# Per-image dynamic 7x7 depthwise convolution followed by a Fourier-domain mixing layer

A Trainium2 kernel in raw Bass, and a series of changes to it. Each change is traced through the code, then its result is given.

`layer0` overlaps two batches: in each pass of 32 steps between the first and the last, the engines convolve batch `b` and prepare filters for batch `b + 1`. SP loads image steps into the four-slot ring `xs`, DVE shifts copies, Pool expands band weights into `ws`, PE accumulates into the two banks of `conv_ps`, and ACT adds `cbias` into the two-slot `stage` for storing to `y_out`. The preparation work is spread over the steps by the tables `PE_AT`, `DVE_AT`, `XP_AT` and `BORDER_AT`. Counting semaphores such as `step_done`, `evacuated`, `expanded` and `xp_stored` order the engines, each against a total that grows by a fixed amount per batch. `forward`, `mix` and `backward` then transform, mix and add back 128 of the channels.

## The inputs

The reference program's inputs, by name, type and shape:

~~~text
x: float32 [16, 512, 64, 64]
L0_conv_K_w: float32 [49, 512]
L0_conv_K_b: float32 [49]
L0_conv_conv0_w: float32 [512, 512]
L0_conv_conv0_b: float32 [512]
L0_conv_ln_w: float32 [512, 7, 7]
L0_conv_ln_b: float32 [512, 7, 7]
L0_conv_conv1_w: float32 [512, 512]
L0_conv_conv1_b: float32 [512]
L1_conv_weights1: float32 [64, 64, 64, 64]
L1_conv_weights2: float32 [64, 64, 64, 64]
~~~

## The kernel

This version passes the check below. Parts that the changes do not touch are left out, as marked.

~~~python
import numpy as np
from contextlib import ExitStack
import concourse.bass as bass
from concourse import mybir
from concourse.alu_op_type import AluOpType as ALU
F32 = mybir.dt.float32
ACT = mybir.ActivationFunctionType
AX = mybir.AxisListType
P = 128
B, C, H, W = 16, 512, 64, 64
HW = H * W
K = 7
TAPS = K * K
PAD = K // 2
T = C // P
GN_EPS = 1e-5
LN_EPS = 1e-5
GN_CH = 16
EROWS = 8
KBLK = H // EROWS + 1
WP = W + 2 * PAD
ERUN = KBLK * WP
XCH = EROWS * ERUN
COPIES = 4
LOADED = 2
QCH = P // (COPIES * EROWS)
QUADS = P // (QCH * EROWS)
SLOTS = QCH * QUADS
G = C // SLOTS
JQ = 2
BAND = 3 * EROWS - 1
BROW = COPIES * BAND * JQ
WIN = 2 * EROWS * JQ
XR = 4
WR = 4
GH = G // 2
TK = 64
HALF = HW // 2
NB = 512
PE_AT = {0: ["mean"], 1: ["var"], 3: ["logit_bias", "logits0"], 4: ["logits1", "logits2"],
         5: ["logits3"], 6: ["peer_max"], 8: ["total"],
         18: ["taps"], 19: ["conv0"], 20: ["ln_mean"], 21: ["ln_var"], 23: ["conv1"], 24: ["bias_fold"]}
for _n in range(9):
    PE_AT.setdefault(9 + _n, [])[:0] = ([f"gather{2 * _n}"] + ([f"gather{2 * _n + 1}"] if _n < 8 else []))
DVE_AT = {0: ["group_mean"], 1: ["group_var"], 2: ["group_rstd"], 3: ["logit_bias", "logits0"],
          4: ["logits1", "logits2"], 5: ["logits3", "logit_max"], 6: ["peer_max"],
          17: ["normalise"], 18: ["taps"], 19: ["conv0"], 20: ["ln_mean"], 21: ["ln_var"], 22: ["ln_relu"],
          23: ["conv1"]}
for _n in range(8):
    DVE_AT[9 + _n] = ["total"] * (_n == 0) + [f"turned{2 * _n}", f"turned{2 * _n + 1}"]
STATS_AT = 24
XP_AT = {1 + 2 * u: u for u in range(2 * T)}
EXP_AT = 7
ROOT_AT, LN_ROOT_AT = 1, 21
BORDER_AT = {4 + 2 * u: u for u in range(2 * T)}
IMAGE_AT = 18
BAND_AT = 25
BANDS_IN = 27
AHEAD = 2
EXPAND_AHEAD = 3
ETURN_AT = [9, 11, 13, 15]
def layer0(nc, x_in, y_out, xpad, band, kw_t, k_b, c0_t, c0_b, c1_t, c1_b, ln_w, ln_b, consts, batches):
    with ExitStack() as ctx:
        def sb(name, shape):
            return ctx.enter_context(nc.sbuf_tensor(name, shape, F32))
        def sem(name):
            return ctx.enter_context(nc.semaphore(name))
        xt = sb("xt", [P, T, HW])
        xp = sb("xp", [P, EROWS, KBLK, WP])
        z = sb("z", [P, HALF])
        e_t = sb("e_t", [P, 2, NB])
# ... lines 72 to 115 left out
        ch_mask = sb("ch_mask", [P, QCH])
        stage = sb("stage", [P, 2, 2, NB])
        def bank(name):
            return ctx.enter_context(nc.psum_tensor(name, [P, NB], F32))
# ... lines 120 to 125 left out
        mean_ps, var_ps = small_ps[:, 0:T], small_ps[:, T:2 * T]
        zb_ps, peer_ps, tot_ps = small_ps[:, 8:9], small_ps[:, 10:11], small_ps[:, 12:13]
        lnm_ps, lnv_ps = small_ps[:, 14:15], small_ps[:, 16:17]
        fil_ps = small_ps[:, 32:32 + T * TAPS].rearrange("p (t k) -> p t k", t=T)
        fil2_ps = small_ps[:, 256:256 + T * TAPS].rearrange("p (t k) -> p t k", t=T)
        consts_in = sem("consts_in")
        x_in_s = [sem(f"x_loaded{t}") for t in range(T)]
        x_padded = sem("x_padded")
        pads_set = sem("pads_set")
        xp_stored = [sem("xp_stored0"), sem("xp_stored1")]
        band_stored = sem("band_stored")
        bands_in = [sem("bands_in0"), sem("bands_in1")]
        expanded = sem("expanded")
        xs_in = [sem(f"xs_in{i}") for i in range(XR)]
        xs_clear = sem("xs_clear")
        shifted = sem("shifted")
        step_done = sem("step_done")
        evacuated = sem("evacuated")
        stored = [sem("stored0"), sem("stored1")]
        passed = sem("passed")
        pool_passed = sem("pool_passed")
        sp_passed = sem("sp_passed")
        dve_step = sem("dve_step")
        act_root = sem("act_root")
# ... lines 150 to 171 left out
        NCONST = 16 * 17
        RIMS = 7
        block = ctx.enter_context(nc.Block())
        def over_batches(eng, body, peeled=1):
            body(None)
            if batches > peeled:
                with eng.Fori(0, batches - peeled) as b:
                    body(b)
            for b in range(max(batches - peeled, 0), batches):
                body(b)
        def plan(b):
            if b is None:
                return False, 0
            if isinstance(b, int) and b == batches - 1:
                return True, None
            return True, b + 1
        @block.sync
        def _(sp):
            for dst, src in ((kw, kw_t), (kb2, k_b), (c0, c0_t), (c1, c1_t), (c0b, c0_b), (c1b, c1_b),
# ... lines 191 to 193 left out
                             (ch_mask, consts["ch_mask"])):
                sp.dma_start(dst[:], src).then_inc(consts_in, 16)
            sp.wait_ge(xs_clear, 1)
            def load_bands(b, h):
                if not (isinstance(b, int) and b == 0):
                    sp.wait_ge(expanded, b * (2 * G) - 2 * G + 2 * GH * (h + 1) + 2)
                    sp.sem_inc(sp_passed, 1)
                sp.wait_ge(band_stored, b * (16 * T) + 16 * T)
                sp.sem_inc(sp_passed, 1)
                for j in range(COPIES):
                    for ch in range(QCH):
                        off = (GH * h * SLOTS + ch) * BROW + j * BAND * JQ
                        row = band[b, off:off + WIN]
                        src = bass.AP(row.tensor, row.offset, [[JQ, EROWS], [QCH * BROW, GH * QUADS], [1, WIN]])
                        p0 = (j * QCH + ch) * EROWS
                        sp.dma_start(bands[p0:p0 + EROWS, GH * QUADS * h:GH * QUADS * (h + 1), :], src
                                     ).then_inc(bands_in[h], 16)
            def load_step(b, g):
                sp.wait_ge(step_done, b * G + g + 1)
                img = xpad[b, g * SLOTS * XCH:(g + 1) * SLOTS * XCH].rearrange("(q p w) -> p q w", q=QUADS, w=ERUN)
                for j in range(LOADED):
                    sp.dma_start(xs[32 * j:32 * j + 32, g % XR, :, 0:ERUN - j], img[:, :, j:ERUN]).then_inc(xs_in[g % XR], 16)
            def store_steps(b, g):
                sp.wait_ge(evacuated, b * G + g + 1 + 2)
                sp.sem_inc(sp_passed, 1)
                s = (g // 2) % 2
                img = y_out[b].rearrange("(s g) (k e) w -> e s g k w", g=G, e=EROWS)
                for e in range(EROWS):
                    sp.dma_start(img[e, :, g - 1:g + 1], stage[e::EROWS, s].rearrange("p g (k w) -> p g k w", w=W)
                                 ).then_inc(stored[s], 16)
            def first_steps(b, g):
                if g == 0:
                    for half in range(2):
                        sp.wait_ge(xp_stored[half], b * (16 * T) + 16 * T)
                load_step(b, g)
            def batch(b, last):
                for g in range(G):
                    if g + XR < G:
                        load_step(b, g + XR)
                    elif not last:
                        first_steps(b + 1, g + XR - G)
                    if g == 2:
                        load_bands(b, 1)
                    if g == BANDS_IN and not last:
                        load_bands(b + 1, 0)
                    if g % 2:
                        store_steps(b, g)
            load_bands(0, 0)
            for g in range(XR):
                first_steps(0, g)
            with sp.Fori(0, batches - 1) as b:
                batch(b, False)
            batch(batches - 1, True)
        @block.gpsimd
        def _(pool):
            nc.gpsimd.memset(xs[:], 0.0).then_inc(xs_clear, 1)
            nc.gpsimd.memset(bandw[:], 0.0).then_inc(xs_clear, 1)
            def load_image(b, u):
                t, part = u // 2, slice(HALF * (u % 2), HALF * (u % 2) + HALF)
                pool.dma_start(xt[:, t, part], x_in[b, t * P:(t + 1) * P].rearrange("c h w -> c (h w)")[:, part]
                               ).then_inc(x_in_s[t], 16)
            def expand(b, g):
                if g % GH == 0:
                    pool.wait_ge(bands_in[g // GH], b * (16 * COPIES * QCH) + 16 * COPIES * QCH)
                pool.wait_ge(step_done, b * G + g + 1 + XR - WR)
                for s in range(2):
                    lo = (1 - s) * EROWS * JQ
                    win = bands[:, QUADS * g:QUADS * (g + 1), lo:lo + WIN // 2]
                    nc.gpsimd.tensor_tensor(ws[:, g % WR, :, s], win.unsqueeze(2).broadcast_to([P, QUADS, QCH, WIN // 2]),
                                            ch_mask[:].unsqueeze(1).unsqueeze(3).broadcast_to([P, QUADS, QCH, WIN // 2]),
                                            ALU.mult).then_inc(expanded, 1)
            def border(b, u):
                t, half = divmod(u, 2)
                pool.wait_ge(s_kws, b + 1)
                if u >= 2:
                    pool.wait_ge(xp_stored[half], b * (16 * T) + 16 * t)
                pool.sem_inc(pool_passed, 1)
                lo = 4 * half
                rims = [xp[:, lo:lo + 4, :, 0:PAD], xp[:, lo:lo + 4, :, WP - PAD:WP]]
                if half == 0:
                    rims += [xp[:, 0:4, KBLK - 1, PAD:WP - PAD]]
                else:
                    rims += [xp[:, EROWS - PAD:EROWS, 0, PAD:WP - PAD], xp[:, 4:EROWS - PAD, KBLK - 1, PAD:WP - PAD]]
                for rim in rims:
                    nc.gpsimd.tensor_scalar(rim, rim, 0.0, mean[:, t:t + 1], ALU.mult, ALU.add).then_inc(pads_set, 1)
                pool.wait_ge(x_padded, b * (2 * T) + u + 1)
                pool.wait_ge(pads_set, b * (RIMS * T) + RIMS * t + (RIMS if half else 3) + 1)
                dst = xpad[b].rearrange("(g s h w) -> h s g w", g=G, s=SLOTS, h=2)[half, 4 * t:4 * t + 4]
                pool.dma_start(dst, xp[:, lo:lo + 4].rearrange("p e k w -> p (e k w)")).then_inc(xp_stored[half], 16)
            def prep_at(b, g):
                if g in BORDER_AT:
                    border(b, BORDER_AT[g])
                if IMAGE_AT <= g < IMAGE_AT + 2 * T and not (isinstance(b, int) and b == batches - 1):
                    if g == IMAGE_AT:
                        pool.wait_ge(pe_step["xturn"], 32 * b + 32)
                        pool.wait_ge(x_padded, b * (2 * T) + 2 * T)
                    load_image(b + 1, g - IMAGE_AT)
                if g == BAND_AT:
                    pool.wait_ge(s_band, b + 1)
                    for t in range(T):
                        dst = band[b].rearrange("(g s w) -> s g w", g=G, s=SLOTS)[4 * t:4 * t + 4]
                        pool.dma_start(dst, bandw[:, t].rearrange("p j u q -> p (j u q)")).then_inc(band_stored, 16)
            def body(b):
                conv, a = plan(b)
                for g in range(G):
                    if conv and g + EXPAND_AHEAD < G:
                        expand(b, g + EXPAND_AHEAD)
                    elif a is not None and g + EXPAND_AHEAD >= G:
                        expand(a, g + EXPAND_AHEAD - G)
                    if a is not None:
                        prep_at(a, g)
            pool.sem_inc(expanded, 2)
            nc.gpsimd.memset(xp[:], 0.0).then_inc(pads_set, 1)
            pool.wait_ge(pads_set, 1)
            for u in range(2 * T):
                load_image(0, u)
            over_batches(pool, body, peeled=2)
        @block.scalar
        def _(act):
            act.wait_ge(consts_in, NCONST)
            act.sem_inc(evacuated, 2)
            for s in range(2):
                act.sem_inc(stored[s], 16)
            def pad_copy(b, u):
                t, half = divmod(u, 2)
                act.wait_ge(x_in_s[t], b * 32 + 32)
                if u >= 2 or not (isinstance(b, int) and b == 0):
                    act.wait_ge(xp_stored[half], b * (16 * T) + 16 * t)
                src = xt[:, t, :].rearrange("p (k h w) -> p h k w", h=EROWS, w=W)
                for lo, hi, k in ((0, 4, 0),) if half == 0 else ((4, EROWS - PAD, 0), (EROWS - PAD, EROWS, 1)):
                    rows = src[:, 0:EROWS - PAD] if k == 0 else src[:, EROWS - PAD:EROWS]
                    rows = rows[:, ::-1][:, lo - (EROWS - PAD) * k:hi - (EROWS - PAD) * k]
                    ins = nc.scalar.copy(xp[:, lo:hi, k:k + KBLK - 1, PAD:PAD + W], rows)
                ins.then_inc(x_padded, 1)
            def evacuate(b, g):
                s = (g // 2) % 2
                act.wait_ge(step_done, b * G + g + 1 + XR)
                if g == 0:
                    act.wait_ge(pe_step["cbias"], b + 1)
                    act.wait_ge(evacuated, b * G + 2)
                    nc.scalar.copy(cbias[:], bias_ps[:, 0:G]).then_inc(cbias_set, 1)
                    act.wait_ge(cbias_set, b + 1)
                if g % 2 == 0:
                    act.wait_ge(stored[s], b * (16 * EROWS * G // 4) + 16 * EROWS * (g // 4) + 16)
                nc.scalar.activation(stage[:, s, g % 2, :], conv_ps[g % 2][:], ACT.Identity,
                                     bias=cbias[:, g:g + 1]).then_inc(evacuated, 1)
            def prep_at(b, g):
                if g in XP_AT:
                    pad_copy(b, XP_AT[g])
                if g == ROOT_AT:
                    act.wait_ge(s_var, b + 1)
                    nc.scalar.activation(root[:], var[:], ACT.Sqrt).then_inc(act_root, 1)
                if g == EXP_AT:
                    act.wait_ge(s_nzmax, b + 1)
                    nc.scalar.activation(z[:], z[:], ACT.Exp, bias=nzmax[:, 0:1], accum_out=esum[:, 0:1]).then_inc(act_exp, 1)
                if g in ETURN_AT:
                    r = ETURN_AT.index(g)
                    act.wait_ge(pe_step["eturn"], 4 * b + r + 1)
                    if r >= 2:
                        act.wait_ge(pe_step["taps"], b * 16 + 4 * (r - 1))
                    nc.scalar.copy(e_t[:, r % 2, :], eturn_ps[:]).then_inc(act_eturn, 1)
                if g == LN_ROOT_AT:
                    act.wait_ge(s_lnvar, b + 1)
                    nc.scalar.activation(ln_s[:, 3:4], ln_s[:, 2:3], ACT.Sqrt).then_inc(act_root, 1)
            def body(b):
                conv, a = plan(b)
                for g in range(G):
                    if conv:
                        evacuate(b, g)
                    if a is not None:
                        prep_at(a, g)
            over_batches(act, body)
            for s in range(2):
                act.wait_ge(stored[s], batches * 16 * EROWS * G // 4 + 16)
        @block.vector
        def _(dve):
# ... lines 370 to 374 left out
            def done(ins):
                ins.then_inc(dve_step, 1)
                n[0] += 1
            def settle():
                dve.wait_ge(dve_step, base[0] + n[0])
            def shift(b, g):
                half = LOADED * QCH * EROWS
                dve.wait_ge(xs_in[g % XR], b * (16 * LOADED * G // XR) + 16 * LOADED * (g // XR + 1))
                v.tensor_copy(xs[half:2 * half, g % XR, :, 0:ERUN - LOADED], xs[0:half, g % XR, :, LOADED:ERUN]
                              ).then_inc(shifted, 1)
            def stats_of(b, i):
                t, k = divmod(i, HW // NB)
                if k == 0:
                    dve.wait_ge(x_in_s[t], b * 32 + 32)
                done(v.bn_stats(stats[:, t, k, :], xt[:, t, k * NB:(k + 1) * NB]))
            def stats_end(b):
                settle()
                dve.sem_inc(passed, 1)
                for t in range(T):
                    done(v.bn_aggr(mv[:, t, :], stats[:, t].rearrange("p i s -> p (i s)")))
                settle()
                dve.sem_inc(s_stat, 1)
            def group_mean(b):
                dve.wait_ge(pe_step["mean"], b + 1)
                dve.wait_ge(pads_set, RIMS * T * b + 1)
                done(v.tensor_copy(mean[:], mean_ps))
                settle()
                done(v.tensor_tensor(dev[:], mv[:, :, 0], mean[:], ALU.subtract))
                settle()
                done(v.tensor_tensor(dev[:], dev[:], dev[:], ALU.mult))
                settle()
                v.tensor_tensor(dev[:], dev[:], mv[:, :, 1], ALU.add).then_inc(s_dev, 1)
            def group_var(b):
                dve.wait_ge(pe_step["var"], b + 1)
                v.tensor_scalar(var[:], var_ps, GN_EPS, None, ALU.add).then_inc(s_var, 1)
            def group_rstd(b):
                dve.wait_ge(act_root, 2 * b + 1)
# ... lines 412 to 426 left out
            def logit_bias(b):
                dve.wait_ge(pe_step["zbias"], b + 1)
                done(v.tensor_tensor(zbias[:], kb2[:], zb_ps, ALU.subtract))
                settle()
            def logits(b, i):
                dve.wait_ge(pe_step["logits"], 4 * b + i + 1)
                v.tensor_scalar(z[:, i * NB:(i + 1) * NB], turn_ps[i % 2][:], zbias[:, 0:1], None, ALU.add).then_inc(s_z, 1)
            def logit_max(b):
                dve.wait_ge(s_z, 4 * b + 4)
                v.tensor_reduce(zmax[:], z[:], AX.X, ALU.max).then_inc(s_zmax, 1)
            def peer_max(b):
                dve.wait_ge(pe_step["peer"], b + 1)
                done(v.tensor_tensor(nzmax[:], zmax[:], peer_ps, ALU.max))
                settle()
                v.tensor_scalar(nzmax[:], nzmax[:], -1.0, None, ALU.mult).then_inc(s_nzmax, 1)
            def total(b):
                dve.wait_ge(pe_step["total"], b + 1)
                v.reciprocal(rsum[:], tot_ps).then_inc(s_rsum, 1)
            def turned(b, k):
# ... lines 446 to 450 left out
            def normalise(b):
                dve.wait_ge(pe_step["taps"], 16 * b + 16)
                dve.wait_ge(s_rsum, b + 1)
                v.tensor_scalar(taps_n[:], taps_ps[:], rsum[:, 0:1], None, ALU.mult).then_inc(s_tapsn, 1)
            def taps(b):
                dve.wait_ge(pe_step["fold"], b + 1)
# ... lines 457 to 478 left out
            def ln_var(b):
                dve.wait_ge(pe_step["lnv"], b + 1)
                v.tensor_scalar(ln_s[:, 2:3], lnv_ps, LN_EPS, None, ALU.add).then_inc(s_lnvar, 1)
            def ln_relu(b):
                dve.wait_ge(act_root, 2 * b + 2)
# ... lines 484 to 499 left out
                settle()
                v.tensor_scalar(fil0[:], fil0[:], 0.0, None, ALU.max).then_inc(s_relu, 1)
            def conv1(b):
                dve.wait_ge(pe_step["conv1"], b + 1)
# ... lines 504 to 533 left out
            def body(b):
                conv, a = plan(b)
                if a is None:
                    more = False
                else:
                    more = not (isinstance(a, int) and a == batches - 1)
                    n[0], base[0] = 0, a * DVE_STEPS + chunks + T
                for g in range(G):
                    if conv and g + AHEAD < G:
                        shift(b, g + AHEAD)
                    elif a is not None and g + AHEAD >= G:
                        shift(a, g + AHEAD - G)
                    if a is not None:
                        for name in DVE_AT.get(g, ()):
                            pieces[name](a)
                    if more and g >= STATS_AT:
                        for i in range(per_step):
                            stats_of(a + 1, per_step * (g - STATS_AT) + i)
                        if g == G - 1:
                            stats_end(a + 1)
                if more:
                    assert n[0] == DVE_STEPS, n
            for i in range(chunks):
                stats_of(0, i)
            stats_end(0)
            over_batches(dve, body, peeled=2)
        @block.tensor
        def _(pe):
            mm = nc.tensor.matmul
            pe.wait_ge(consts_in, NCONST)
            pe.sem_inc(step_done, XR)
            def conv_step(b, g, s):
                if s == 0:
                    pe.wait_ge(shifted, b * G + g + 1)
                    pe.wait_ge(expanded, b * (2 * G) + 2 * g + 2 + 2)
                    pe.wait_ge(evacuated, b * G + g + 1)
                out = conv_ps[g % 2]
                for jq in range(JQ):
                    for q in range(QUADS):
                        lhs = ws[:, g % WR, q, s].rearrange("p c (e q) -> p (c e) q", q=JQ)[:, :, jq]
                        rhs = xs[:, g % XR, q, :].rearrange("p (k w) -> p k w", w=WP)[
                            :, s:s + KBLK - 1, COPIES * jq:COPIES * jq + W]
                        ins = mm(out[32 * q:32 * q + 32, :], lhs, rhs, start=s == 0 and jq == 0, stop=s == 1 and jq == JQ - 1)
                if s == 1:
                    ins.then_inc(step_done, 1)
            def mean_(b):
                pe.wait_ge(s_stat, b + 1)
                mm(mean_ps, group_avg[:], mv[:, :, 0], start=True, stop=True).then_inc(pe_step["mean"], 1)
            def var_(b):
                pe.wait_ge(s_dev, b + 1)
                mm(var_ps, group_avg[:], dev[:], start=True, stop=True).then_inc(pe_step["var"], 1)
            def logit_bias(b):
                pe.wait_ge(s_kws, b + 1)
                for h in range(2):
                    for t in range(T):
                        ins = mm(zb_ps[TK * h:TK * h + TK], kws[:, t, :], mean[:, t:t + 1], start=t == 0, stop=t == T - 1)
                ins.then_inc(pe_step["zbias"], 1)
            def logits(b, i):
                if i >= 2:
                    pe.wait_ge(s_z, 4 * b + i - 1)
                else:
                    pe.wait_ge(s_xt, 32 * b)
                for t in range(T):
# ... lines 597 to 599 left out
                ins.then_inc(pe_step["logits"], 1)
            def peer_max(b):
                pe.wait_ge(s_zmax, b + 1)
                mm(peer_ps, peer[:], zmax[:], start=True, stop=True).then_inc(pe_step["peer"], 1)
            def total(b):
                pe.wait_ge(act_exp, b + 1)
                mm(tot_ps, both[:], esum[:], start=True, stop=True).then_inc(pe_step["total"], 1)
            def gather(b, i):
                if i < 16 and i % 4 == 0:
# ... lines 609 to 634 left out
            def taps(b):
# ... lines 636 to 639 left out
                ins.then_inc(pe_step["fold"], 1)
            def dense(b, weights, src, dst, ready, signal):
                pe.wait_ge(ready, b + 1)
                for o in range(T):
# ... lines 644 to 646 left out
            def ln_mean(b):
                pe.wait_ge(s_fmv, b + 1)
                mm(lnm_ps, all_avg[:], fmv[:, 0:1], start=True, stop=True).then_inc(pe_step["lnm"], 1)
            def ln_var(b):
                pe.wait_ge(s_lndev, b + 1)
                mm(lnv_ps, all_avg[:], ln_s[:, 1:2], start=True, stop=True).then_inc(pe_step["lnv"], 1)
            def bias_fold(b):
                pe.wait_ge(s_fmask, b + 1)
                if not (isinstance(b, int) and b == 0):
                    pe.wait_ge(cbias_set, b)
                for t in range(T):
                    ins = mm(bias_ps[:, 0:G], slot_sel[:, t, :], fmask[:, t, :], start=t == 0, stop=t == T - 1)
                ins.then_inc(pe_step["cbias"], 1)
            steps = {"mean": mean_, "var": var_, "logit_bias": logit_bias, "peer_max": peer_max, "total": total,
                     "taps": taps, "ln_mean": ln_mean, "ln_var": ln_var, "bias_fold": bias_fold,
                     "conv0": lambda b: dense(b, c0, fil, fil2_ps, s_fil, pe_step["conv0"]),
                     "conv1": lambda b: dense(b, c1, fil0, fil_ps, s_relu, pe_step["conv1"])}
            for i in range(4):
                steps[f"logits{i}"] = lambda b, i=i: logits(b, i)
            for i in range(17):
                steps[f"gather{i}"] = lambda b, i=i: gather(b, i)
            def body(b):
                conv, a = plan(b)
                for g in range(G):
                    work = PE_AT.get(g, ()) if a is not None else ()
                    if conv:
                        conv_step(b, g, 0)
                    for name in work[:-1]:
                        steps[name](a)
                    if conv:
                        conv_step(b, g, 1)
                    for name in work[-1:]:
                        steps[name](a)
            over_batches(pe, body)
DVE_STEPS = 84
def layer0_constants():
    i = np.arange(P)
    f = np.float32
    group_avg = (i[:, None] // GN_CH == i[None] // GN_CH).astype(f) / f(GN_CH)
    peer = (i[:, None] == (i[None] + TK) % P).astype(f)
    fold = np.zeros((P, TAPS), f)
    for h in range(2):
        fold[TK * h + np.arange(TAPS), np.arange(TAPS)] = 1
    slot_sel = np.zeros((P, T, P), f)
    for t in range(T):
        slot_sel[:, t, :] = (4 * t + i[:, None] // G == i[None] // EROWS)
    step_mask = (i[:, None] % G == np.arange(G)[None]).astype(f)
    ident = np.eye(P, dtype=f)
    ch_mask = (i[:, None] // EROWS % QCH == np.arange(QCH)[None]).astype(f)
    return {"ch_mask": ch_mask, "ident": ident, "group_avg": group_avg, "all_avg": np.full((P, P), 1 / P, f), "peer": peer,
            "both": ident + peer, "fold": fold, "slot_sel": slot_sel, "step_mask": step_mask}
def layer0_layouts(K_w, K_b, c0_w, c0_b, ln_w, ln_b, c1_w, c1_b):
    def taps(a):
        return a.reshape(*a.shape[:-1], K, K)[..., ::-1, :].reshape(a.shape)
    def rows(a):
        return np.ascontiguousarray(a.reshape(T, P, -1).transpose(1, 0, 2))
# ... lines 703 to 709 left out
FCH = 64
HALFK = H // 2 + 1
SGRP = FCH // GN_CH
RI = 2
SPEC = W * RI
KQ = 16
def forward(nc, y_out, spec, consts, batches):
    with ExitStack() as ctx:
        def sb(name, shape):
            return ctx.enter_context(nc.sbuf_tensor(name, shape, F32))
        def sem(name):
            return ctx.enter_context(nc.semaphore(name))
# ... lines 722 to 735 left out
        h_ps = [ctx.enter_context(nc.psum_tensor(f"h_ps{i}", [P, NB], F32)) for i in range(2)]
        w_ps = [ctx.enter_context(nc.psum_tensor(f"w_ps{i}", [P, NB], F32)) for i in range(2)]
        s_ps = ctx.enter_context(nc.psum_tensor("s_ps", [P, NB], F32))
# ... lines 739 to 751 left out
        NH = FCH // 4
        NW = HALFK // 3
        STEPS = 20
        block = ctx.enter_context(nc.Block())
        def pairs(eng, body):
            with eng.Fori(0, batches // 2) as i:
                for k in range(2):
                    body(2 * i + k, k, 2 * i)
        @block.sync
        def _(sp):
            for dst, src in ((half_avg, consts["half_avg"]), (fh, consts["fh"]), (fw, consts["fw"])):
                sp.dma_start(dst[:], src).then_inc(consts_in, 16)
            def body(b, k, b0):
                sp.wait_ge(img_used, b + 1)
                for blk in range(2):
                    lo = blk * (C - FCH)
                    sp.dma_start(img[FCH * blk:FCH * (blk + 1), k], y_out[b, lo:lo + FCH].rearrange("c h w -> h c w")
                                 ).then_inc(img_in[k], 16)
            pairs(sp, body)
        @block.gpsimd
        def _(pool):
            def body(b, k, b0):
                pool.wait_ge(xh_done, b * NW + NW + 2)
                pool.dma_start(spec[:, :, b, :].rearrange("k c s -> c k s"), xh[:, k]).then_inc(spec_out, 16)
                pool.wait_ge(spec_out, b * 16 + 16)
                pool.sem_inc(spec_free, 1)
            pairs(pool, body)
        @block.vector
        def _(dve):
            v = nc.vector
            counts = []
            def body(b, k, b0):
                n = [0]
                def done(ins):
                    ins.then_inc(dve_step, 1)
                    n[0] += 1
                def settle():
                    dve.wait_ge(dve_step, b * STEPS + n[0])
# ... lines 790 to 809 left out
                dve.wait_ge(pe_var, b + 1)
                v.tensor_scalar(var[:], s_ps[:, SGRP:2 * SGRP], GN_EPS, None, ALU.add).then_inc(s_var, 1)
                dve.wait_ge(s_root, b + 1)
                dve.wait_ge(s_norm, b * SGRP + 1)
# ... lines 814 to 843 left out
            def body(b, k, b0):
                act.wait_ge(s_var, b + 1)
                nc.scalar.activation(root[:], var[:], ACT.Sqrt).then_inc(s_root, 1)
                for i in range(NH):
                    act.wait_ge(h_done, b * NH + i + 1)
                    if i == 0:
                        act.wait_ge(w_done, b0 * NW + 1)
                    src = h_ps[i % 2][:, 0:4 * 2 * HALFK].rearrange("p (c g k) -> p c g k", c=4, g=2)
                    nc.scalar.copy(zh[:, k, :, 4 * i:4 * i + 4, :].rearrange("p g c k -> p c g k"), src).then_inc(zh_done, 1)
            pairs(act, body)
        @block.tensor
        def _(pe):
# ... lines 856 to 858 left out
            def body(b, k, b0):
                pe.wait_ge(s_stat, b + 1)
                mm(s_ps[:, 0:SGRP], half_avg[:], mv[:, :, 0], start=True, stop=True).then_inc(pe_mean, 1)
                pe.wait_ge(s_dev, b + 1)
                mm(s_ps[:, SGRP:2 * SGRP], half_avg[:], dev[:], start=True, stop=True).then_inc(pe_var, 1)
                pe.wait_ge(s_norm, b * SGRP + SGRP + 1)
                for i in range(NH):
                    pe.wait_ge(zh_done, b * NH + i + 1)
                    for c in range(4):
                        for r in range(RI):
                            ins = mm(h_ps[i % 2][FCH * r:FCH * r + FCH, 2 * HALFK * c:2 * HALFK * (c + 1)],
                                     img[:, k, 4 * i + c, :], fh[:, r, :], start=True, stop=True)
                    ins.then_inc(h_done, 1)
                pe.wait_ge(h_done, b * NH + NH)
                pe.sem_inc(img_used, 1)
                pe.wait_ge(zh_done, b * NH + NH + 2)
                for i in range(NW):
                    pe.wait_ge(xh_done, b * NW + i + 1)
                    for j in range(3):
                        lhs = zh[:, k].rearrange("p g c k -> p (g c) k")[:, :, 3 * i + j]
                        ins = mm(w_ps[(k * NW + i) % 2][:, SPEC * j:SPEC * (j + 1)], lhs, fw[:], start=True, stop=True)
                    ins.then_inc(w_done, 1)
            pe.sem_inc(w_done, 1)
            pairs(pe, body)
def mix(nc, w1, w2, spec, mixed, cols, consts, batches):
    with ExitStack() as ctx:
        def sb(name, shape):
            return ctx.enter_context(nc.sbuf_tensor(name, shape, F32))
        def sem(name):
            return ctx.enter_context(nc.semaphore(name))
# ... lines 889 to 897 left out
        m_ps = [ctx.enter_context(nc.psum_tensor(f"m_ps{i}", [P, NB], F32)) for i in range(2)]
        c_ps = [ctx.enter_context(nc.psum_tensor(f"c_ps{i}", [P, NB], F32)) for i in range(2)]
# ... lines 900 to 915 left out
        NC = batches * P // NB
        RB = RI * batches
        block = ctx.enter_context(nc.Block())
        def frequencies(eng, body):
            body(0, 0, 1, True)
            with eng.Fori(0, HALFK // 4) as i:
                for j in range(4):
                    body(4 * i + 1 + j, (1 + j) % 2, j // 2, j % 2 == 0)
        @block.sync
        def _(sp):
# ... lines 926 to 935 left out
            def load_spec(kx, par):
                sp.dma_start(xk[:, par], spec[kx].rearrange("c b (k r) -> c b k r", r=RI)).then_inc(xk_in[par], 16)
            def load_mixed(kx):
                sp.dma_start(yt[:], mixed[kx].rearrange("s b c -> s (b c)")).then_inc(yt_in, 16)
# ... lines 940 to 942 left out
            with sp.Fori(0, HALFK // 4 - 1) as i:
                for j in range(4):
# ... lines 945 to 949 left out
                    load_spec(kx + 1, j % 2)
                    sp.wait_ge(y_out, kx * 128)
                    sp.sem_inc(passed, 1)
                    sp.wait_ge(c_done, kx * NC)
                    load_mixed(kx - 1)
            for kx in range(HALFK - 4, HALFK + 1):
# ... lines 956 to 958 left out
                if kx + 1 < HALFK:
                    sp.wait_ge(turned, kx)
                    load_spec(kx + 1, (kx + 1) % 2)
                sp.wait_ge(y_out, kx * 128)
                sp.sem_inc(passed, 1)
                sp.wait_ge(c_done, kx * NC)
# ... lines 965 to 970 left out
            def body(kx, par, ring, first):
                a_row, b_row = (0, 1) if first else (1, 0)
                a, bb = rows_a[:, ring], rows_b[:, ring]
                if isinstance(kx, int):
                    dve.wait_ge(w0_in, 32)
                    bb, b_row = a, 0
                elif first:
                    dve.wait_ge(w_in[ring], 16 * (kx - 1 - 2 * ring) + 64)
                a = a[:, :, W * a_row:W * (a_row + 1)]
                bb = bb[:, :, W * b_row:W * (b_row + 1)]
                for i in range(W // KQ):
                    dve.wait_ge(mixed_done, 4 * kx + i + 3)
                    for blk in range(2):
                        part = slice(FCH * blk, FCH * (blk + 1))
                        out = even[part, i % 2, :, FCH * blk:FCH * (blk + 1)].rearrange("p k o -> p o k")
                        top = W - KQ * i
                        if i == 0:
                            v.tensor_tensor(out[:, :, 0:1], a[part, :, 0:1], bb[part, :, 0:1], ALU.add).then_inc(even_parts, 1)
                            v.tensor_tensor(out[:, :, 1:KQ], a[part, :, 1:KQ], bb[part, :, W - KQ + 1:W][:, :, ::-1], ALU.add
                                            ).then_inc(even_parts, 1)
                        else:
                            v.tensor_tensor(out, a[part, :, KQ * i:KQ * (i + 1)], bb[part, :, top - KQ + 1:top + 1][:, :, ::-1],
                                            ALU.add).then_inc(even_parts, 1)
                    dve.wait_ge(even_parts, 10 * kx + 2 * i + 4)
                    dve.sem_inc(even_done, 1)
            frequencies(dve, body)
        @block.scalar
        def _(act):
            act.sem_inc(y_copied, 2)
            act.sem_inc(c_copied, 2)
            def turn(kx, par):
                act.wait_ge(xk_in[par], (kx - par) * 8 + 16)
                act.wait_ge(mixed_done, 4 * kx)
                nc.scalar.copy(xr[:, par], xk[:, par].rearrange("p b k r -> p k r b")).then_inc(turned, 1)
            def mix_out(kx):
                for i in range(4):
                    act.wait_ge(mixed_done, 4 * kx + i + 1 + 4)
                    if i == 0:
                        act.wait_ge(y_out, kx * 128)
                    nc.scalar.copy(yk[:, 4 * i:4 * i + 4].rearrange("p s c -> p (s c)"), m_ps[i % 2][:]
                                   ).then_inc(y_copied, 1)
                act.wait_ge(y_copied, 4 * kx + 4 + 2)
                dst = mixed[kx].rearrange("(s q r) b c -> q r b s c", q=4, r=RI)
                for q in range(4):
                    for r in range(RI):
                        p0 = q * 32 + r * batches
                        act.dma_start(dst[q, r], yk[p0:p0 + batches]).then_inc(y_out, 16)
            def inverse_out(kx):
                for i in range(NC):
# ... lines 1020 to 1024 left out
                dst = cols.rearrange("w r b c -> w r (b c)")
                act.dma_start(dst[:, kx, :], zt[0:W]).then_inc(z_out, 16)
                im = H + (kx > 0) if isinstance(kx, int) and kx in (0, HALFK - 1) else H // 2 + kx
                act.dma_start(dst[:, im, :], zt[W:2 * W]).then_inc(z_out, 16)
            turn(0, 0)
            mix_out(0)
# ... lines 1031 to 1045 left out
        def _(pe):
# ... lines 1047 to 1063 left out
            def inverse(kx):
                pe.wait_ge(yt_in, 16 * kx + 16)
                for i in range(NC):
                    pe.wait_ge(c_copied, kx * NC + i + 1)
                    mm(c_ps[i % 2][:], gw[:], yt[:, NB * i:NB * (i + 1)], start=True, stop=True).then_inc(c_done, 1)
            products(0, 0)
            with pe.Fori(0, HALFK // 2) as i:
# ... lines 1071 to 1074 left out
def backward(nc, y_out, cols, consts, batches):
    with ExitStack() as ctx:
        def sb(name, shape):
            return ctx.enter_context(nc.sbuf_tensor(name, shape, F32))
        def sem(name):
            return ctx.enter_context(nc.semaphore(name))
# ... lines 1081 to 1083 left out
        ps = [ctx.enter_context(nc.psum_tensor(f"d_ps{i}", [P, NB], F32)) for i in range(4)]
# ... lines 1085 to 1090 left out
        ND = W // 2 // 4
        block = ctx.enter_context(nc.Block())
        def pairs(eng, body):
            with eng.Fori(0, batches // 2) as i:
                for k in range(2):
                    body(2 * i + k, k, 2 * i)
# ... lines 1097 to 1101 left out
            def body(b, k, b0):
                src = cols[:, 0:H, b, :].rearrange("(u v) r c -> v r u c", v=2)
                for v in range(2):
                    if v == 0:
                        sp.wait_ge(added, b * ND - ND + 4 + 2 * ND)
                    sp.dma_start(zb[H * v:H * (v + 1), k], src[v]).then_inc(zb_in[k], 16)
                sp.wait_ge(outs[k], b0 * 16 + 16)
                for blk in range(2):
                    lo = blk * (C - FCH)
                    sp.dma_start(xb[FCH * blk:FCH * (blk + 1), k], y_out[b, lo:lo + FCH].rearrange("c h w -> c (h w)")
                                 ).then_inc(xb_in[k], 16)
# ... lines 1113 to 1116 left out
            def body(b, k, b0):
                pe.wait_ge(zb_in[k], b0 * 16 + 32)
                for i in range(ND):
                    pe.wait_ge(added, b * ND + i + 1 + 2 * ND)
                    for j in range(4):
                        ins = nc.tensor.matmul(ps[i % 4][:, P * j:P * (j + 1)], zb[:, k, 4 * i + j, :], gh[:], start=True, stop=True)
                    ins.then_inc(d_done, 1)
# ... lines 1124 to 1127 left out
            def body(b, k, b0):
                dve.wait_ge(xb_in[k], b0 * 16 + 32)
                img = xb[:, k].rearrange("p (h w) -> p w h", w=W)
                for i in range(ND):
                    dve.wait_ge(d_done, b * ND + i + 1)
                    cols_ = img[:, 8 * i:8 * i + 8, :]
                    nc.vector.tensor_tensor(cols_, ps[i % 4][:].rearrange("p (w h) -> p w h", w=8), cols_, ALU.add).then_inc(added, 1)
# ... lines 1135 to 1137 left out
            def body(b, k, b0):
                act.wait_ge(added, b * ND + ND + 4 + 2 * ND)
                for blk in range(2):
                    lo = blk * (C - FCH)
                    act.dma_start(y_out[b, lo:lo + FCH].rearrange("c h w -> c (h w)"), xb[FCH * blk:FCH * (blk + 1), k]
                                  ).then_inc(outs[k], 16)
# ... lines 1144 to 1172 left out
def build(nc, ap, out, consts):
    def scratch(name, shape):
        return nc.dram_tensor(name, shape, F32).ap()
# ... lines 1176 to 1183 left out
_OUT = ((B, C, H, W), "float32")
def kernel(x, L0_conv_K_w, L0_conv_K_b, L0_conv_conv0_w, L0_conv_conv0_b, L0_conv_ln_w, L0_conv_ln_b,
# ... lines 1186 to 1196 left out
    ap = {n[3:]: nc.dram_tensor(n, a.shape, F32, kind="ExternalInput").ap() for n, a in arrays.items()}
    out = nc.dram_tensor("out", _OUT[0], F32, kind="ExternalOutput").ap()
# ... lines 1199 to 1202 left out
~~~

## The check

Each version is built for the chip and then run in the instruction-level simulator with its race detector on. The run must end, and the outputs must be finite and agree with the reference within bounds. A version can fail by a data race (a PSUM bank conflict among them), a semaphore race, a deadlock, NaN or inf, wrong values, a read of memory that it has not written, or a refusal by the build. The simulator fills memory that was never written with NaN and refuses most reads of bytes that still belong to an earlier tile.

## Change 1, to the kernel above

~~~diff
--- before.py
+++ after.py
@@ -267,7 +267,7 @@
                 pool.wait_ge(s_kws, b + 1)
                 if u >= 2:
                     pool.wait_ge(xp_stored[half], b * (16 * T) + 16 * t)
-                pool.sem_inc(pool_passed, 1)
+                    pool.sem_inc(pool_passed, 1)
                 lo = 4 * half
                 rims = [xp[:, lo:lo + 4, :, 0:PAD], xp[:, lo:lo + 4, :, WP - PAD:WP]]
                 if half == 0:
@@ -330,7 +330,6 @@
                 act.wait_ge(step_done, b * G + g + 1 + XR)
                 if g == 0:
                     act.wait_ge(pe_step["cbias"], b + 1)
-                    act.wait_ge(evacuated, b * G + 2)
                     nc.scalar.copy(cbias[:], bias_ps[:, 0:G]).then_inc(cbias_set, 1)
                     act.wait_ge(cbias_set, b + 1)
                 if g % 2 == 0:
~~~

The change moves the `pool_passed` increment in `border` under `if u >= 2` and removes the `evacuated` wait ahead of the `cbias` copy in `evacuate`. Two things are to be checked: whether the copy into `cbias` is ordered after the previous batch's last `activation` that reads it, and whether the rim writes in `border` stay ordered behind `s_kws` when `u < 2`.

`evacuated` starts at 2 and every `activation` in `evacuate` adds 1, so `b * G + 2` stands for all 32 activations of every earlier batch. With that wait gone, two waits stand ahead of the `cbias` copy. `step_done` at `b * G + 5`, less the 4 that PE adds at its start, proves `conv_step` 0 of batch `b`, and of `evacuated` that step asked no more than `b * G + 1`. `pe_step["cbias"]` comes from `bias_fold` at step 24 of the pass before, which is earlier still.

One activation is therefore unproven: step 31 of the batch before, whose bias is `cbias[:, 31:32]`. The `stored[s]` wait of step 0 stands behind the copy. Queue order on ACT is not completion, so from batch 1 on the copy writes all 32 columns against a read that nothing has shown finished.

In `border`, `pool.wait_ge(s_kws, b + 1)` keeps its place outside the condition. For `u < 2` the next Pool instruction is the first rim `tensor_scalar`, which that wait holds. That place is sound; the write of `cbias` is a race.

Verdict: it fails with a data race.

Result: the version failed with a data race.

~~~text
RaceCondition: Single-core race (core 0)
WRITE(cbias) without proper synchronization with prior op READ(cbias) which is Activation instruction #71, but this WRITE is only synchronized with Activation instructions through #70.
Prior Instruction I-2725 : ACT Activation wait:S[step_done]>=R[Activation_tmp_2722] out=[dt.float32@stage_set+1536:[[2048, 128], [1, 512]]] in=[dt.float32@conv_ps1_set:[[512, 128], [1, 512]], dt.float32@cbias_set+31:[[32, 128], [1, 1]], 1, 0] func=ActivationFunctionType.Identity  update:S[evacuated]++1
Current Instruction I-2491 : ACT TensorCopy wait:S[pe_cbias]>=R[Activation_tmp_2488] out=[dt.float32@cbias_set:[[32, 128], [1, 32]]] in=[dt.float32@bias_ps_set:[[512, 128], [1, 32]]]  update:S[cbias_set]++1
~~~

## Change 2, to the kernel above

~~~diff
--- before.py
+++ after.py
@@ -55,7 +55,7 @@
 BORDER_AT = {4 + 2 * u: u for u in range(2 * T)}
 IMAGE_AT = 18
 BAND_AT = 25
-BANDS_IN = 27
+BANDS_IN = 28
 AHEAD = 2
 EXPAND_AHEAD = 3
 ETURN_AT = [9, 11, 13, 15]
@@ -213,34 +213,16 @@
                 img = xpad[b, g * SLOTS * XCH:(g + 1) * SLOTS * XCH].rearrange("(q p w) -> p q w", q=QUADS, w=ERUN)
                 for j in range(LOADED):
                     sp.dma_start(xs[32 * j:32 * j + 32, g % XR, :, 0:ERUN - j], img[:, :, j:ERUN]).then_inc(xs_in[g % XR], 16)
-            def store_steps(b, g):
-                sp.wait_ge(evacuated, b * G + g + 1 + 2)
-                sp.sem_inc(sp_passed, 1)
-                s = (g // 2) % 2
-                img = y_out[b].rearrange("(s g) (k e) w -> e s g k w", g=G, e=EROWS)
-                for e in range(EROWS):
-                    sp.dma_start(img[e, :, g - 1:g + 1], stage[e::EROWS, s].rearrange("p g (k w) -> p g k w", w=W)
-                                 ).then_inc(stored[s], 16)
-            def first_steps(b, g):
-                if g == 0:
-                    for half in range(2):
-                        sp.wait_ge(xp_stored[half], b * (16 * T) + 16 * T)
-                load_step(b, g)
             def batch(b, last):
+                for half in range(2):
+                    sp.wait_ge(xp_stored[half], b * (16 * T) + 16 * T)
                 for g in range(G):
-                    if g + XR < G:
-                        load_step(b, g + XR)
-                    elif not last:
-                        first_steps(b + 1, g + XR - G)
-                    if g == 2:
+                    load_step(b, g)
+                    if g == XR - 1:
                         load_bands(b, 1)
                     if g == BANDS_IN and not last:
                         load_bands(b + 1, 0)
-                    if g % 2:
-                        store_steps(b, g)
             load_bands(0, 0)
-            for g in range(XR):
-                first_steps(0, g)
             with sp.Fori(0, batches - 1) as b:
                 batch(b, False)
             batch(batches - 1, True)
@@ -267,7 +249,7 @@
                 pool.wait_ge(s_kws, b + 1)
                 if u >= 2:
                     pool.wait_ge(xp_stored[half], b * (16 * T) + 16 * t)
-                pool.sem_inc(pool_passed, 1)
+                    pool.sem_inc(pool_passed, 1)
                 lo = 4 * half
                 rims = [xp[:, lo:lo + 4, :, 0:PAD], xp[:, lo:lo + 4, :, WP - PAD:WP]]
                 if half == 0:
@@ -330,13 +312,18 @@
                 act.wait_ge(step_done, b * G + g + 1 + XR)
                 if g == 0:
                     act.wait_ge(pe_step["cbias"], b + 1)
-                    act.wait_ge(evacuated, b * G + 2)
                     nc.scalar.copy(cbias[:], bias_ps[:, 0:G]).then_inc(cbias_set, 1)
                     act.wait_ge(cbias_set, b + 1)
                 if g % 2 == 0:
                     act.wait_ge(stored[s], b * (16 * EROWS * G // 4) + 16 * EROWS * (g // 4) + 16)
                 nc.scalar.activation(stage[:, s, g % 2, :], conv_ps[g % 2][:], ACT.Identity,
                                      bias=cbias[:, g:g + 1]).then_inc(evacuated, 1)
+                if g % 2:
+                    act.wait_ge(evacuated, b * G + g + 1 + 2)
+                    img = y_out[b].rearrange("(s g) (k e) w -> e s g k w", g=G, e=EROWS)
+                    for e in range(EROWS):
+                        act.dma_start(img[e, :, g - 1:g + 1], stage[e::EROWS, s].rearrange("p g (k w) -> p g k w", w=W)
+                                      ).then_inc(stored[s], 16)
             def prep_at(b, g):
                 if g in XP_AT:
                     pad_copy(b, XP_AT[g])
~~~

The change issues the `y_out` stores from the scalar queue, has `load_step` fetch only the current batch's steps, moves the `load_bands` calls, and drops two synchronisation steps. Two things are to be checked: whether every wait in the sync queue's new order can be met without a load queued behind it, and whether each `stage` slot is stored only after both its activations and rewritten only after `stored`.

`step_done` starts at 4, so `load_step(b, g)` waits for conv step `g - 4`, whose inputs were loaded earlier in the queue. `load_bands(b, 1)` follows `load_step(b, 3)`, which already needs all of batch `b - 1`; its `expanded` count, `b * 64 + 2`, is just those batches' expansions. `load_bands(b + 1, 0)` follows `load_step(b, 28)`. It needs `b * 64 + 34`, the expansions through step 15, and the band stores of Pool's step 25. That step begins with `expand(b, 28)`, which needs conv step 24. `DVE_AT` and `PE_AT` end at steps 23 and 24, behind `shift(b, 25)` and conv step 24. Loads 0 to 25 feed all of this and stand in front. The next `xp_stored` counts come from Pool's steps 4 to 18.

After an odd step ACT waits for `b * G + g + 3` on `evacuated`; less the initial 2, both activations of the pair are finished. Eight stores then add 128 to `stored[s]`. The even step waits for 1024 per batch, 128 per earlier pair and the initial 16, so every earlier store of the slot has landed. The wait at step 31 also covers the last reader of `cbias`.

Verdict: it passes the check.

Result: the version passed the check.

## Change 3, to the kernel above

~~~diff
--- before.py
+++ after.py
@@ -562,20 +562,21 @@
             mm = nc.tensor.matmul
             pe.wait_ge(consts_in, NCONST)
             pe.sem_inc(step_done, XR)
-            def conv_step(b, g, s):
-                if s == 0:
-                    pe.wait_ge(shifted, b * G + g + 1)
-                    pe.wait_ge(expanded, b * (2 * G) + 2 * g + 2 + 2)
-                    pe.wait_ge(evacuated, b * G + g + 1)
+            def conv_step(b, g):
+                pe.wait_ge(shifted, b * G + g + 1)
+                pe.wait_ge(expanded, b * (2 * G) + 2 * g + 2 + 2)
+                pe.wait_ge(evacuated, b * G + g + 1)
                 out = conv_ps[g % 2]
-                for jq in range(JQ):
-                    for q in range(QUADS):
-                        lhs = ws[:, g % WR, q, s].rearrange("p c (e q) -> p (c e) q", q=JQ)[:, :, jq]
-                        rhs = xs[:, g % XR, q, :].rearrange("p (k w) -> p k w", w=WP)[
-                            :, s:s + KBLK - 1, COPIES * jq:COPIES * jq + W]
-                        ins = mm(out[32 * q:32 * q + 32, :], lhs, rhs, start=s == 0 and jq == 0, stop=s == 1 and jq == JQ - 1)
-                if s == 1:
-                    ins.then_inc(step_done, 1)
+                n = 0
+                for s in range(2):
+                    for jq in range(JQ):
+                        for q in range(QUADS):
+                            lhs = ws[:, g % WR, q, s].rearrange("p c (e q) -> p (c e) q", q=JQ)[:, :, jq]
+                            rhs = xs[:, g % XR, q, :].rearrange("p (k w) -> p k w", w=WP)[
+                                :, s:s + KBLK - 1, COPIES * jq:COPIES * jq + W]
+                            ins = mm(out[32 * q:32 * q + 32, :], lhs, rhs, start=n < QUADS, stop=n >= 12)
+                            n += 1
+                ins.then_inc(step_done, 1)
             def mean_(b):
                 pe.wait_ge(s_stat, b + 1)
                 mm(mean_ps, group_avg[:], mv[:, :, 0], start=True, stop=True).then_inc(pe_step["mean"], 1)
@@ -668,15 +669,11 @@
             def body(b):
                 conv, a = plan(b)
                 for g in range(G):
-                    work = PE_AT.get(g, ()) if a is not None else ()
                     if conv:
-                        conv_step(b, g, 0)
-                    for name in work[:-1]:
-                        steps[name](a)
-                    if conv:
-                        conv_step(b, g, 1)
-                    for name in work[-1:]:
-                        steps[name](a)
+                        conv_step(b, g)
+                    if a is not None:
+                        for name in PE_AT.get(g, ()):
+                            steps[name](a)
             over_batches(pe, body)
 DVE_STEPS = 84
 def layer0_constants():
~~~

The change issues all sixteen matmuls of a `conv_step` together, derives `start` and `stop` from a counter `n`, and runs the `PE_AT` work after the step. Two things are to be checked: whether `n < QUADS` and `n >= 12` mark the first and last matmul of each quadrant's group, and whether the later place of the `PE_AT` work leaves every wait between engines satisfiable.

The loops run `s`, `jq`, `q`, so `n` is 8s + 4jq + q. `n < QUADS` selects `s` 0 with `jq` 0, and `n >= 12` selects `s` 1 with `jq` 1. Each `q` writes `out[32 * q:32 * q + 32, :]`, one quadrant of one 512-column bank. The Trainium skill's page "PSUM — Partial Sum Buffer" states that a first matmul clears the written bits of its bank only in the quadrants it writes. Quadrant `q` thus starts at `n` = q, adds at 4 + q and 8 + q, and stops at 12 + q; matmul 15 carries `step_done`.

The `PE_AT` work of step `g` keeps its own order and still precedes `conv_step(b, g + 1)`. `conv_step(b, g)` needs `shift(b, g)`, the first work of DVE's step `g - 2`, `expand(b, g)`, the first of Pool's step `g - 3`, and `evacuate(b, g - 2)`, the first of ACT's step `g - 2`. Those engines must have finished preparation only through step `g - 3`. `DVE_AT` places each consumer at its PE entry's step or later, such as `peer_max` at 6 and 6 and `total` at 9 after 8. The chain leads back to PE work already issued. The order of PE's waits is also the same as before the change, since the `s` 1 half had none.

Verdict: it passes the check.

Result: the version passed the check.

## Change 4, on top of change 3

~~~diff
--- before.py
+++ after.py
@@ -55,7 +55,7 @@
 BORDER_AT = {4 + 2 * u: u for u in range(2 * T)}
 IMAGE_AT = 18
 BAND_AT = 25
-BANDS_IN = 27
+BANDS_IN = 28
 AHEAD = 2
 EXPAND_AHEAD = 3
 ETURN_AT = [9, 11, 13, 15]
@@ -213,34 +213,16 @@
                 img = xpad[b, g * SLOTS * XCH:(g + 1) * SLOTS * XCH].rearrange("(q p w) -> p q w", q=QUADS, w=ERUN)
                 for j in range(LOADED):
                     sp.dma_start(xs[32 * j:32 * j + 32, g % XR, :, 0:ERUN - j], img[:, :, j:ERUN]).then_inc(xs_in[g % XR], 16)
-            def store_steps(b, g):
-                sp.wait_ge(evacuated, b * G + g + 1 + 2)
-                sp.sem_inc(sp_passed, 1)
-                s = (g // 2) % 2
-                img = y_out[b].rearrange("(s g) (k e) w -> e s g k w", g=G, e=EROWS)
-                for e in range(EROWS):
-                    sp.dma_start(img[e, :, g - 1:g + 1], stage[e::EROWS, s].rearrange("p g (k w) -> p g k w", w=W)
-                                 ).then_inc(stored[s], 16)
-            def first_steps(b, g):
-                if g == 0:
-                    for half in range(2):
-                        sp.wait_ge(xp_stored[half], b * (16 * T) + 16 * T)
-                load_step(b, g)
             def batch(b, last):
+                for half in range(2):
+                    sp.wait_ge(xp_stored[half], b * (16 * T) + 16 * T)
                 for g in range(G):
-                    if g + XR < G:
-                        load_step(b, g + XR)
-                    elif not last:
-                        first_steps(b + 1, g + XR - G)
-                    if g == 2:
+                    load_step(b, g)
+                    if g == XR - 1:
                         load_bands(b, 1)
                     if g == BANDS_IN and not last:
                         load_bands(b + 1, 0)
-                    if g % 2:
-                        store_steps(b, g)
             load_bands(0, 0)
-            for g in range(XR):
-                first_steps(0, g)
             with sp.Fori(0, batches - 1) as b:
                 batch(b, False)
             batch(batches - 1, True)
@@ -267,7 +249,7 @@
                 pool.wait_ge(s_kws, b + 1)
                 if u >= 2:
                     pool.wait_ge(xp_stored[half], b * (16 * T) + 16 * t)
-                pool.sem_inc(pool_passed, 1)
+                    pool.sem_inc(pool_passed, 1)
                 lo = 4 * half
                 rims = [xp[:, lo:lo + 4, :, 0:PAD], xp[:, lo:lo + 4, :, WP - PAD:WP]]
                 if half == 0:
@@ -330,13 +312,18 @@
                 act.wait_ge(step_done, b * G + g + 1 + XR)
                 if g == 0:
                     act.wait_ge(pe_step["cbias"], b + 1)
-                    act.wait_ge(evacuated, b * G + 2)
                     nc.scalar.copy(cbias[:], bias_ps[:, 0:G]).then_inc(cbias_set, 1)
                     act.wait_ge(cbias_set, b + 1)
                 if g % 2 == 0:
                     act.wait_ge(stored[s], b * (16 * EROWS * G // 4) + 16 * EROWS * (g // 4) + 16)
                 nc.scalar.activation(stage[:, s, g % 2, :], conv_ps[g % 2][:], ACT.Identity,
                                      bias=cbias[:, g:g + 1]).then_inc(evacuated, 1)
+                if g % 2:
+                    act.wait_ge(evacuated, b * G + g + 1 + 2)
+                    img = y_out[b].rearrange("(s g) (k e) w -> e s g k w", g=G, e=EROWS)
+                    for e in range(EROWS):
+                        act.dma_start(img[e, :, g - 1:g + 1], stage[e::EROWS, s].rearrange("p g (k w) -> p g k w", w=W)
+                                      ).then_inc(stored[s], 16)
             def prep_at(b, g):
                 if g in XP_AT:
                     pad_copy(b, XP_AT[g])
~~~

The change moves the `y_out` stores to the scalar queue, limits `load_step` to the current batch, shifts the `load_bands` calls, and removes the `evacuated` wait ahead of the `cbias` copy. Two things are to be checked: whether `cbias` is rewritten only after the previous batch's last `activation` has read it, and whether `load_bands(b + 1, 0)` at `BANDS_IN` can complete before the `load_step` calls queued behind it.

The last reader of `cbias` in batch `b - 1` is the `activation` of step 31. ACT's next instructions are the added ones: `act.wait_ge(evacuated, b * G + g + 1 + 2)`, which with that batch and step comes to 32b + 2, and then eight stores. `evacuated` begins at 2 and gains 32 per batch, so the count proves every activation through step 31 complete. The copy into `cbias` for batch `b` comes later in the same program. In batch 0 it has no earlier reader.

`load_bands(b + 1, 0)` waits for `expanded` at 64b + 34, the expansions through step 15, which are the readers of the first half of `bands`. It also waits for `band_stored` at 64b + 128, the four stores of Pool's step 25. Pool enters that step with `expand(b, 28)`, which needs conv step 24. The preparation tables end at DVE's step 23 and PE's step 24, behind `shift(b, 25)` and `conv_step(b, 24)`. Their image data come from loads 0 to 25, all ahead of `load_bands`. Loads 29 to 31, queued behind it, are needed by none of this, so the wait passes and they follow.

Verdict: it passes the check.

Result: the version passed the check.

## Change 5, on top of change 4

~~~diff
--- before.py
+++ after.py
@@ -383,7 +383,7 @@
                 dve.sem_inc(s_stat, 1)
             def group_mean(b):
                 dve.wait_ge(pe_step["mean"], b + 1)
-                dve.wait_ge(pads_set, RIMS * T * b + 1)
+                dve.wait_ge(pads_set, 4 * T * b + 1)
                 done(v.tensor_copy(mean[:], mean_ps))
                 settle()
                 done(v.tensor_tensor(dev[:], mv[:, :, 0], mean[:], ALU.subtract))
~~~

The change lowers the per-batch factor in the `pads_set` wait of `group_mean` from `RIMS * T` to `4 * T`. Two things are to be checked: whether all rim instructions of the previous batch's `border` calls have read `mean` before the `tensor_copy` overwrites it, and whether the path from `load_image` through `x_in_s`, the statistics and `pe_step["mean"]` carries that order for every batch.

`pads_set` gets 1 from the memset of `xp` and then, per batch, 3 rims for half 0 and 4 for half 1 over four tiles, 28 in all. The new wait asks for 16b + 1 where 28b + 1 would name every earlier rim. For batch 1 that is 17 of 29, so by itself it leaves 12 rims that may still read `mean`.

Pool closes this gap itself. `border(b - 1, 7)` falls at step 18 and, ahead of its store, waits for `pads_set` at 28(b - 1) + 21 + 7 + 1, which equals 28b + 1: all rims are finished. Only after that, in the same step, does `prep_at` issue `load_image(b, 0)`, and the other seven loads follow through step 25.

`stats_of(b, i)` on DVE waits for `x_in_s[t]` at 32b + 32, so it needs both loads of batch `b` for that tile. `stats_end` then raises `s_stat`, PE's `mean_` raises `pe_step["mean"]`, and `group_mean(b)` waits for it before the `tensor_copy` into `mean`. This holds for every `b` from 1 on. Batch 0 has no earlier rim, and its wait is 1 under either factor.

Verdict: it passes the check.

Result: the version passed the check.

## Change 6, to the kernel above

~~~diff
--- before.py
+++ after.py
@@ -267,7 +267,7 @@
                 pool.wait_ge(s_kws, b + 1)
                 if u >= 2:
                     pool.wait_ge(xp_stored[half], b * (16 * T) + 16 * t)
-                pool.sem_inc(pool_passed, 1)
+                    pool.sem_inc(pool_passed, 1)
                 lo = 4 * half
                 rims = [xp[:, lo:lo + 4, :, 0:PAD], xp[:, lo:lo + 4, :, WP - PAD:WP]]
                 if half == 0:
@@ -330,13 +330,18 @@
                 act.wait_ge(step_done, b * G + g + 1 + XR)
                 if g == 0:
                     act.wait_ge(pe_step["cbias"], b + 1)
-                    act.wait_ge(evacuated, b * G + 2)
                     nc.scalar.copy(cbias[:], bias_ps[:, 0:G]).then_inc(cbias_set, 1)
                     act.wait_ge(cbias_set, b + 1)
                 if g % 2 == 0:
                     act.wait_ge(stored[s], b * (16 * EROWS * G // 4) + 16 * EROWS * (g // 4) + 16)
                 nc.scalar.activation(stage[:, s, g % 2, :], conv_ps[g % 2][:], ACT.Identity,
                                      bias=cbias[:, g:g + 1]).then_inc(evacuated, 1)
+                if g % 2:
+                    act.wait_ge(evacuated, b * G + g + 1 + 2)
+                    img = y_out[b].rearrange("(s g) (k e) w -> e s g k w", g=G, e=EROWS)
+                    for e in range(EROWS):
+                        act.dma_start(img[e, :, g - 1:g + 1], stage[e::EROWS, s].rearrange("p g (k w) -> p g k w", w=W)
+                                      ).then_inc(stored[s], 16)
             def prep_at(b, g):
                 if g in XP_AT:
                     pad_copy(b, XP_AT[g])
~~~

The change adds `y_out` stores on the scalar queue after each odd step of `evacuate`, keeps `store_steps` on the sync queue, drops the `evacuated` wait before the `cbias` copy, and makes one `pool_passed` increment conditional. Two things are to be checked: whether the `stored[s]` thresholds prove that every DMA reading a `stage` slot has finished, and whether all writes to the same `y_out` bytes are ordered.

Each pair of steps now has two sets of stores. ACT issues eight DMAs after the odd step and SP's `store_steps` issues eight more, and all sixteen add 16 to the same `stored[s]`, 256 per pair. The wait before a slot is rewritten still counts `16 * EROWS * (g // 4) + 16`, 128 per pair. At step 4 of batch 0 it asks for 144, which half of the sixteen DMAs of pair 0 can supply, so slot 0 of `stage` may be overwritten while the others read it.

The destinations fail earlier. For steps 0 and 1 both queues wait for `evacuated >= 4`, and then both write `img[e, :, 0:2]` from `stage[e::EROWS, 0]`. Neither waits for the other's DMAs. The Trainium skill's page "DMA: Bandwidth & Descriptors" says that only a waited completion semaphore orders two DMAs. The two writes of the same `y_out` bytes are therefore unordered at the very first pair, before step 4 arrives. Those writes carry equal bytes at first; on a chip the damage comes through the short `stored` count, when a late store reads a rewritten slot.

Verdict: it fails with a data race.

Result: the version failed with a data race.

~~~text
RaceCondition: Single-core race (core 0)
WRITE(out) without proper synchronization with prior op WRITE(out) that updates stored0 to 32, but this WRITE only waited on stored0 >= 16. Both are SDMA packets (numbered per (queue, engine) ring, over the whole run, in the order their producers registered them): prior is packets on HWDGE queue of Activation (qActDynamicHW) engines 0,1,2,3,4,5,6,7,8,9,10,11,12,13,14,15 (#0 on engine 0); current is packets on HWDGE queue of SP (qSPDynamicHW) engines 0,1,2,3,4,5,6,7,8,9,10,11,12,13,14,15 (#45 on engine 0): different DMA queues, and nothing but a waited semaphore orders packets across queues. Re [cut]
[cut]
~~~
